# A change to a kernel

A Trainium2 kernel in raw Bass. Each change is traced through the code before it is run; then its result is given, and at the end why.

## The inputs

From the reference program:

~~~python
kernel_name = 'mk_seq_postln_d1_jaxref_r8_38e36b'
~~~

The reference program's inputs, by name, type and shape:

~~~text
L0_attn_x: float32 [32, 256, 128]
L0_attn_in_proj_w: float32 [512, 128]
L0_attn_in_proj_b: float32 [512]
L0_attn_conv_w: float32 [256, 1, 4]
L0_attn_conv_b: float32 [256]
L0_attn_A_log: float32 [256, 16]
L0_attn_B_param: float32 [256, 16]
L0_attn_C_param: float32 [256, 16]
L0_attn_log_dt: float32 [256]
L0_attn_out_proj_w: float32 [128, 256]
L0_attn_out_proj_b: float32 [128]
L0_ffn_shared_w1: float32 [256, 128]
L0_ffn_shared_w2: float32 [128, 256]
L0_ffn_expert_w1: float32 [8, 256, 128]
L0_ffn_expert_w2: float32 [8, 128, 256]
L0_ffn_router_w: float32 [8, 128]
L0_ffn_ln_gamma: float32 [128]
L0_ffn_ln_beta: float32 [128]
~~~

## The kernel

This version passes the check below. Parts that the changes do not touch are left out, as marked.

~~~python
from contextlib import ExitStack
import concourse.bass as bass
from concourse import mybir
F32 = mybir.dt.float32
I32 = mybir.dt.int32
ALU = mybir.AluOpType
ACT = mybir.ActivationFunctionType
AX = mybir.AxisListType
P = 128
BATCH, SEQ, DM = 32, 256, 128
TOK = BATCH * SEQ
DI = 256
NH = DI // P
NST = 16
L = 32
CH = SEQ // L
NC = BATCH * CH
NI = 32
TAPS = 4
BLK = 512
NBLK = TOK // BLK
BB = BLK // SEQ
CB = BLK // L
TB = BLK // P
NT = TOK // P
NE = 8
FF = 256
FH = FF // P
# ... lines 29 to 37 stand in the diff
READY = tuple(t - NE + 1 if t < NT else NPOS for t in R_TILE[1:])
FIRST = (0, *READY[:-1])
PAGES = 72
# ... lines 41 to 55 stand in the diff
            return ctx.enter_context(nc.sbuf_tensor(name, shape, dt))
        def sem(name):
            return ctx.enter_context(nc.semaphore(name))
        banks = ctx.enter_context(nc.psum_tensor("bank", [P, 4096], F32))
        bank = [banks[:, 512 * n:512 * (n + 1)] for n in range(8)]
        u_reg = sb("u_reg", [P, NH * NI * NC])
        t_reg = sb("t_reg", [P, NT * ROW])
        e_reg = sb("e_reg", [P, NH * NI * P])
        o_reg = sb("o_reg", [P, NH * NI * P])
        work = sb("work", [P, 7200])
        u_all = u_reg[:, :].rearrange("p (a h g i c) -> p a h g i c", a=HALVES, h=NH, i=NI, c=2)
        toep = t_reg[:, 0:NH * NI * P].rearrange("p (h i m) -> p h i m", h=NH, i=NI)
        enter = e_reg[:, :].rearrange("p (h i m) -> p h i m", h=NH, i=NI)
        leave = o_reg[:, :].rearrange("p (h i m) -> p h i m", h=NH, i=NI)
# ... lines 70 to 80 left out
        gate = [[work[:, 1024 + 512 * (2 * r + h):1536 + 512 * (2 * r + h)] for h in range(NH)] for r in range(2)]
        yT = [[work[:, 3072 + 512 * (2 * r + h):3584 + 512 * (2 * r + h)] for h in range(NH)] for r in range(3)]
        late = sb("late", [P, 2048])
# ... lines 84 to 105 left out
        pages_at = sb("pages_at", [P, PAGES], I32)
        ident = sb("ident", [P, P])
        decay = sb("decay", [P, NI])
        first_mask = sb("first_mask", [P, BATCH, CH])
        stats = [sb(f"stats{r}", [P, TB, 6]) for r in range(2)]
        mv = sb("mv", [P, NT, 2])
# ... lines 112 to 119 stand in the diff
        w_tap3 = logits[:, 0:4, :].rearrange("p e t -> p (e t)")
        slot = sb("slot", [P, NT], I32)
        weights_at = sb("weights_at", [P, PAGES], I32)
        sc = u_reg
        dt_ = sc[:, 0:2]
        a_ = sc[:, 8:40].rearrange("p (h n) -> p h n", h=NH)
        db = sc[:, 40:72].rearrange("p (h n) -> p h n", h=NH)
        wk = sc[:, 72:104].rearrange("p (h n) -> p h n", h=NH)
        aexp = sc[:, 104:136].rearrange("p (h n) -> p h n", h=NH)
        t_rev = sc[:, 136:168]
        t_fwd = sc[:, 168:200]
        pw_r = sc[:, 256:1280].rearrange("p (h n t) -> p h n t", h=NH, n=NST)
        pw_f = sc[:, 1280:2304].rearrange("p (h n t) -> p h n t", h=NH, n=NST)
        pw = sc[:, 256:2304]
# ... lines 134 to 146 stand in the diff
        w1T = u_reg[:, 0:GW]
        w2T = u_reg[:, GW:2 * GW]
        scales = sb("scales", [P, 96])
        WR = [FH * (1 + NE), 1 + NE]
        WD = [DM, FF]
        scale = [scales[:, 0:18], scales[:, 18:27]]
        above = [scales[:, 32:50], scales[:, 50:59]]
        below = [scales[:, 64:82], scales[:, 82:91]]
        WC = 5
# ... lines 156 to 177 left out
        rel, before, inside = part(288, 8), part(296, 8), part(304, 8)
# ... lines 179 to 182 left out
        wide8 = late[:, 512:512 + NE * MAXT].rearrange("p (e t) -> p e t", e=NE)
        lead = {n: late[:, at:at + NE * n] for n, at in ((24, 704), (20, 896))}
        e8, qv, lead2 = late[:, 1120:1128], late[:, 1128:1129], late[:, 1136:1152]
        tri = late[:, 1792:1920]
        ones = late[:, 1920:2048]
# ... lines 188 to 206 stand in the diff
        @block.sync
        def _(sp):
            for dst, src in ((logdt, log_dt), (alog, a_log), (bpar, b_par), (cpar, c_par), (w_nat, in_w_nat)):
                sp.dma_start(dst, src).then_inc(S["params_in"], 16)
            for k in range(NBLK):
# ... lines 212 to 217 stand in the diff
            for k in range(NBLK):
                if k < 2:
                    sp.wait_ge(S["a_mm"], NBLK - 1 + k)
                else:
                    sp.wait_ge(S["c_x2"], k - 1)
# ... lines 223 to 231 stand in the diff
                    n2 = nat[1].rearrange("p (e f) -> p e f", f=FF)
                    sp.dma_start(n1[:, 0, :, :], sw1.rearrange("(h p) d -> p h d", p=P)).then_inc(S["w_in1"], 16)
                    for e in range(NE):
                        sp.dma_start(n1[:, 1 + e, :, :], ew1[e].rearrange("(h p) d -> p h d", p=P)).then_inc(S["w_in1"], 16)
                    sp.wait_ge(S["b_y"], W_AT)
# ... lines 237 to 242 stand in the diff
                    if j % LOAD == 0 and j <= FIRST[b] < j + LOAD:
                        sp.wait_ge(S["r_dve"], r_at(b, 28))
                    if j == FIRST[b]:
                        sp.wait_ge(S[f"scat{b}"], 16 * TB * ROUTE[b])
                if j % LOAD == 0:
                    sp.load(page_regs, pages_at[0:1, j:j + LOAD])
                at = sp.snap(page_regs[j % LOAD], min_val=0, max_val=PAGES - 1)
                if j >= ZS:
                    sp.wait_ge(S["d_t"], (j - ZS) // LOAD + 1)
                if j >= ZN:
                    sp.wait_ge(S["d_f"], j - ZN + 1)
# ... lines 254 to 259 stand in the diff
        def _(pe):
            mm = nc.tensor.matmul
            pe.wait_ge(S["params_in"], 16 * NPAR)
            pe.wait_ge(S["w3_s"], NH)
            pe.wait_ge(S["consts"], 8)
            for h in range(NH):
                last = nc.tensor.transpose(bank[7][:, h * P:(h + 1) * P], w_nat[:, h, :], ident[:, :])
            last.then_inc(S["w3_t"], 1)
            for k in range(NBLK):
# ... lines 269 to 272 left out
                for h in range(NH):
                    mm(bank[2 * (k % 2) + h][:, :], w_in[:, h * P:(h + 1) * P], xT_sb[k % 2],
                       start=True, stop=True).then_inc(S["a_x1"], 1)
                if k == 0:
                    pe.wait_ge(S["w3_c"], 1)
                for h in range(NH):
# ... lines 279 to 287 stand in the diff
                if not peel:
                    pe.wait_ge(S["b_h"], i - 1)
                for h in range(NH):
                    last = mm(halved(bank[4 + r]), enter[:, h, bass.ds(i, 1), :].rearrange("p a m -> p (a m)"),
                              u_all[:, :, h, :, i, :],
                              start=(h == 0), stop=(h == NH - 1))
                last.then_inc(S["b_s"], 1)
            def outputs(i, r, peel, then):
# ... lines 296 to 303 left out
                for h in range(NH):
                    ov = bank[2 * r + h][:, 0:NC].rearrange("p (b c) -> p b c", c=CH)
                    last = mm(ov[:, :, 1:CH], leave[:, h, bass.ds(i, 1), :].rearrange("p a m -> p (a m)"),
# ... lines 307 to 330 left out
            def x2(k):
# ... lines 332 to 336 left out
                for h in range(NH):
                    last = mm(bank[h][:, :], w_in[:, DI + h * P:DI + (h + 1) * P], xT_sb[k % 2], start=True, stop=True)
                last.then_inc(S["c_x2"], 1)
            def out_tile(k, j):
                at = 1024 + 1024 * (k % 2) + 512 * (j // 2) + XW * (j % 2)
                return banks[:, at:at + XW]
            def project(k):
                pe.wait_ge(S["c_xb"], k + 1)
                if k == 0:
                    pe.wait_ge(S["params_late"], 16 * 5)
                    pe.wait_ge(S["g_ext"], 2)
# ... lines 348 to 355 stand in the diff
                    for h in range(NH):
                        last = mm(out_tile(k, j), yT[k % 3][h][:, cols], w_ext[:, h, :], start=False, stop=(h == NH - 1))
                last.then_inc(S["c_out"], 1)
            def count(b):
                pe.wait_ge(S["r_dve"], r_at(b, 5))
# ... lines 361 to 370 left out
            def turn_w(g):
# ... lines 372 to 375 left out
                for m in range(4):
                    last = nc.tensor.transpose(bank[7][:, m * P:(m + 1) * P], tern_block(4 * g + m)[0], ident[:, :])
# ... lines 378 to 391 left out
            def turn(g):
                if g >= 2:
                    pe.wait_ge(S["d_h"], g - 1)
                for j in range(LOAD * g, min(LOAD * (g + 1), NPOS)):
                    pe.wait_ge(S[f"d_in{j % ZS}"], 16 * (j // ZS + 1))
                    last = nc.tensor.transpose(bank[g % 2][:, j % LOAD * P:(j % LOAD + 1) * P], zs[j % ZN][:, 0:DM], ident[:, :])
                last.then_inc(S["d_t"], 1)
            def up(j):
                g, m = divmod(j, LOAD)
                pe.wait_ge(S["d_h"], g + 1)
                if j >= 3:
                    pe.wait_ge(S["d_act"], j - 2)
# ... lines 404 to 412 stand in the diff
                pe.wait_ge(S["d_act"], j + 1)
                if D_PREV[j] >= 0:
                    pe.wait_ge(S["d_f"], D_PREV[j] + 1)
                if D_BANK[j] == 6:
                    pe.wait_ge(S["r_dve"], r_at(NB - 1, 28))
                for h in range(FH):
                    mm(bank[D_BANK[j]][:, 0:DM], hs[j % 4][:, h * P:(h + 1) * P], w2T[:, h * P:(h + 1) * P],
# ... lines 420 to 426 stand in the diff
            turn(0)
            pe.wait_ge(S["c_z"], NT)
            pe.wait_ge(S["c_lg"], NBLK)
            for j in range(NPOS + 2):
                if j < NPOS:
                    up(j)
                if j % LOAD == 0 and j // LOAD + 1 < NG:
# ... lines 434 to 441 left out
        def _(act):
            af = nc.scalar.activation
# ... lines 444 to 450 left out
            def evac(k):
# ... lines 452 to 454 left out
                for h in range(NH):
                    act.wait_ge(S["a_x1"], NH * k + h + 1)
                    af(x1p[k % 2][h][:, :, TAPS - 1:], bank[2 * (k % 2) + h][:, :].rearrange("p (b t) -> p b t", b=BB),
                       ACT.Identity, bias=in_b_sb[:, h:h + 1]).then_inc(S["a_evac"], 1)
            def first_tap(k, h):
                act.wait_ge(S["a_evac"], NH * k + h + 1)
                if k:
                    act.wait_ge(S["a_add"], NH * (k - 1) + h + 1)
                af(tmp[h].rearrange("p (b t) -> p b t", b=BB), x1p[k % 2][h][:, :, 0:SEQ], ACT.Copy,
                   scale=conv_w_sb[:, h, 0:1]).then_inc(S["a_tmp"], 1)
            act.wait_ge(S["consts"], 8)
            act.wait_ge(S["tb_dve"], 7)
            act.wait_ge(S["w3_t"], 1)
            af(w_tap3, bank[7][:, 0:DI], ACT.Copy).then_inc(S["w3_c"], 1)
# ... lines 469 to 484 stand in the diff
                for h in range(NH):
                    act.wait_ge(S["a_add"], NH * k + h + 1)
                    af(acc[k % 3][h], acc[k % 3][h], ACT.Silu, bias=tap_bias[:, h:h + 1]).then_inc(S["a_silu"], 1)
# ... lines 488 to 501 stand in the diff
                    af(u_all[:, :, h, :, bass.ds(i, 1), :].rearrange("p a g x c -> p a g (x c)"), halved(bank[2 * r + h]),
                       ACT.Copy).then_inc(S["b_evac"], 1)
            with act.Fori(0, NI // 2) as j:
                b_evac(j * 2, 0)
                b_evac(j * 2 + 1, 1)
# ... lines 507 to 514 stand in the diff
                for h in range(NH):
                    af(gate[k % 2][h], bank[h][:, :], ACT.Silu, bias=in_b_sb[:, 2 + h:3 + h]).then_inc(S["c_gate"], 1)
            def add_out_bias(k):
                act.wait_ge(S[f"cT_in{k % 2}"], 16 * (k // 2 + 1))
                if k >= 3:
                    act.wait_ge(S["c_out"], k - 2)
                af(xb[k % 3], xT_sb[k % 2], ACT.Identity, bias=outb).then_inc(S["c_xb"], 1)
            def out_tile(k, j):
                at = 1024 + 1024 * (k % 2) + 512 * (j // 2) + XW * (j % 2)
                return banks[:, at:at + DM]
            def normalise(k):
# ... lines 526 to 529 left out
                for j in range(TB):
                    t = TB * k + j
                    af(z_rows[:, t, 0:DM], out_tile(k, j), ACT.Identity, bias=nb[:, t:t + 1],
                       scale=kk[:, t:t + 1]).then_inc(S["c_z"], 1)
# ... lines 534 to 567 left out
            def keep_h(g):
                act.wait_ge(S["d_t"], g + 1)
                if g >= 2:
                    act.wait_ge(S["d_up"], min(LOAD * (g - 1), NPOS))
                else:
                    act.wait_ge(S["c_ytr"], NH * NBLK)
                cols = slice(0, P * min(LOAD, NPOS - LOAD * g))
                af(hb[g % 2][:, cols], bank[g % 2][:, cols], ACT.Identity, bias=bet, scale=gam).then_inc(S["d_h"], 1)
            def hidden(j):
                act.wait_ge(S["d_up"], j + 1)
                if j >= 4:
# ... lines 579 to 590 stand in the diff
                    hidden(j)
                    if j % LOAD == 0 and j // LOAD + 1 < NG:
                        keep_h(j // LOAD + 1)
                if j == 1:
                    exponentials(NB - 1)
                if j >= LAG:
                    finish(j - LAG)
        @block.vector
        def _(dve):
            v = nc.vector
            n_tb = [0]
            def table(ins):
                ins.then_inc(S["tb_dve"], 1)
                n_tb[0] += 1
# ... lines 605 to 637 left out
            def conv(k):
# ... lines 639 to 641 left out
                for n, tap in enumerate((2, 1)):
                    for h in range(NH):
# ... lines 644 to 648 left out
                        prev = bank[4 + 2 * (k % 2) + h][:, :].rearrange("p (b t) -> p b t", b=BB) if n == 0 else av
                        v.scalar_tensor_tensor(out=av, in0=x1p[k % 2][h][:, :, tap:tap + SEQ],
                                               scalar=conv_w_sb[:, h, tap:tap + 1], in1=prev, op0=ALU.mult,
                                               op1=ALU.add).then_inc(S["a_conv"], 1)
            conv(0)
            settled()
# ... lines 655 to 665 stand in the diff
                dve.wait_ge(S["tb_zero_dve"], 2)
                for h in range(NH):
                    for q in range(4):
                        rows = slice(32 * q, 32 * q + 32)
                        v.tensor_copy(enter[rows, h, :, 32 * q + 16 * h:32 * q + 16 * h + 16],
                                      etr[rows, h, :, :].rearrange("p n i -> p i n")).then_inc(S["tb_place_dve"], 1)
            def spread(k):
# ... lines 673 to 679 stand in the diff
            for k in range(NBLK):
                if k + 1 < NBLK:
                    conv(k + 1)
# ... lines 683 to 685 left out
            def scan(i, r, peel):
                dve.wait_ge(S["b_s"], i + 1)
                dve.wait_ge(S["b_d0"], i + 1)
                if not peel:
                    dve.wait_ge(S["b_y"], i - 1)
                v.tensor_tensor_scan(states[r], decay_row[r], bank[4 + r][:, 0:NC], 0.0, ALU.mult,
                                     ALU.add).then_inc(S["b_h"], 1)
            scan(0, 0, True)
# ... lines 694 to 701 stand in the diff
            n_w = [0]
            def w_step(make):
                if n_w[0]:
# ... lines 705 to 707 left out
            def w_scale(n, c):
                cols, rows = chunk(n, c)
# ... lines 710 to 717 left out
            def w_compare(n, c, low):
                cols, rows = chunk(n, c)
# ... lines 720 to 731 left out
            for i in range(12, NI):
# ... lines 733 to 743 left out
                if i >= W_AT:
                    for n in range(2 * (i - W_AT), 2 * (i - W_AT) + 2):
                        stage, c = divmod(n, WC)
# ... lines 747 to 750 left out
                        elif stage == 3 or stage == 4:
                            w_compare(1, c, stage == 4)
            def gather(k, h):
                if k >= 3:
                    dve.wait_ge(S["c_out"], k - 2)
                v.transpose(yT[k % 3][h].rearrange("p (g c t) -> p g c t", c=2, t=L),
                            u_all[:, k // HB, h, CB // 2 * (k % HB):CB // 2 * (k % HB + 1), :, :].rearrange("p g i c -> p g c i"))\
                    .then_inc(S["c_ytr"], 1)
# ... lines 759 to 765 stand in the diff
            n_r = [0]
            def r(ins):
                ins.then_inc(S["r_dve"], 1)
                n_r[0] += 1
# ... lines 770 to 801 left out
            def place_rows(b, s):
                t0, t1 = R_TILE[b], R_TILE[b + 1]
                n = t1 - t0
                hot, run, at = (route_rows(m, b) for m in range(3))
# ... lines 806 to 859 left out
            def queue_pages(b, s):
# ... lines 861 to 873 left out
                elif s == 26:
                    r(v.tensor_tensor(queue, queue, both, ALU.add))
                    if final:
                        dve.wait_ge(S["r_dve"], n_r[0])
                        r(v.tensor_tensor(queue[:, 0:1], queue[:, 0:1], unused_q, ALU.add))
                elif s == 27:
                    r(v.tensor_scalar(diag[:, 0, :], ident[:, :], queue[:, 0:1], None, ALU.mult))
                    r(v.tensor_scalar(diag[:, 1, :], ident[:, :], queue[:, 1:2], None, ALU.mult))
                elif s == 28:
# ... lines 883 to 889 stand in the diff
                    first_choice(b, s)
                elif s <= 22:
                    place_rows(b, s)
                else:
                    queue_pages(b, s)
                assert n_r[0] == r_at(b, s), (b, s, n_r[0])
# ... lines 896 to 919 left out
            def shift_and_logits(k):
                dve.wait_ge(S["c_k"], k + 1)
                cols = slice(TB * k, TB * (k + 1))
                for n in range(2):
                    t = TB * k + 2 * n
                    ins = v.tensor_tensor(logits[:, :, t:t + 2].rearrange("p e t -> p t e"), out_pair(k, n)[:, :, DM:XW],
# ... lines 926 to 943 left out
            for k in range(NBLK):
# ... lines 945 to 948 left out
                if k + 3 < NBLK:
                    gather(k + 3, 0)
                beside(k, 10)
                if k + 3 < NBLK:
# ... lines 953 to 970 stand in the diff
                if j >= FR:
                    dve.wait_ge(S["d_y"], j - FR + 1)
                v.scalar_tensor_tensor(out=fb[j % FR], in0=zs[j % ZN][:, 0:DM], scalar=zs[j % ZN][:, DM + 2:DM + 3],
                                       in1=bank[D_BANK[j]][:, 0:DM], op0=ALU.mult, op1=ALU.add).then_inc(S["d_f1"], 1)
            def add_routed(j):
                g, m = divmod(j, LOAD)
                dve.wait_ge(S["d_f1"], j + 1)
                v.scalar_tensor_tensor(out=fb[j % FR], in0=bank[D_BANK[j]][:, DM:2 * DM],
                                       scalar=zs[j % ZN][:, DM + 1:DM + 2], in1=fb[j % FR], op0=ALU.mult,
# ... lines 980 to 1010 stand in the diff
                in_between(j, 0)
                if j >= 1:
                    row_stats(j - 1)
                in_between(j, 1)
                if j < NPOS:
                    add_routed(j)
                in_between(j, 2)
# ... lines 1018 to 1031 stand in the diff
            g.memset(work[:, 1024:3096], 0.0).then_inc(S["consts"], 1)
            g.iota(t_rev, pattern=[[-1, L]], base=L - 1, channel_multiplier=0,
                   allow_small_or_imprecise_dtypes=True).then_inc(S["consts"], 1)
            g.iota(t_fwd, pattern=[[1, L]], base=1, channel_multiplier=0,
                   allow_small_or_imprecise_dtypes=True).then_inc(S["consts"], 1)
            g.memset(ident[:, :], 0.0).then_inc(S["consts"], 1)
            g.memset(first_mask[:, :, :], 1.0).then_inc(S["consts"], 1)
            g.memset(half_neg[:, :], -0.5).then_inc(S["consts"], 1)
            g.memset(half_pos[:, :], 0.5)
            pool.wait_ge(S["consts"], 6)
            g.memset(first_mask[:, :, 0:1], 0.0).then_inc(S["consts"], 1)
            g.affine_select(out=ident[:, :], in_=ident[:, :], compare_op=ALU.not_equal, fill=1.0, base=0,
# ... lines 1044 to 1055 stand in the diff
                    pool.wait_ge(S["a_conv"], 4 * k + 2 + h + 1)
                    g.tensor_tensor(acc[k % 3][h], acc[k % 3][h], tmp[h], ALU.add).then_inc(S["a_add"], 1)
                if k < 2:
# ... lines 1059 to 1069 stand in the diff
                g.tensor_tensor(decay_row[r], first_mask[:, :, :].rearrange("p b c -> p (b c)"),
                                decay[:, bass.ds(i, 1)].broadcast_to([P, NC]), ALU.mult).then_inc(S["b_d0"], 1)
            pool.wait_ge(S["a_tr"], NH * NBLK)
            pool.wait_ge(S["consts"], 8)
# ... lines 1074 to 1104 left out
            def w_subtract(m):
                n, c = divmod(m, WC)
                cols, rows = chunk(n, c)
                pool.wait_ge(S["w_q"], W_LOW[n] + c + 1)
                g.tensor_tensor(tern[n][:, cols], tern[n][:, cols], nat[n][:, cols], ALU.subtract)\
                    .then_inc(S["w_sub"], 1)
            for i in range(26, NI):
                multipliers(i, i % 2, False)
                w_subtract(i - 26)
# ... lines 1114 to 1123 stand in the diff
            def widths(b):
                pool.wait_ge(S["r_dve"], r_at(b, 2))
# ... lines 1126 to 1133 stand in the diff
            def sort_rows(b, first, last):
                if first == 0:
                    pool.wait_ge(S["r_dve"], r_at(b, 22))
                    pool.wait_ge(S["r_sinv"], b + 1)
                    pool.wait_ge(S["c_z"], R_TILE[b + 1])
                    pool.wait_ge(S["r_cst"], 13)
                for t in range(R_TILE[b] + first, R_TILE[b] + last):
                    g.indirect_dma_start(sorted_rows, bass.IndirectOffsetOnAxis(ap=slot[:, t:t + 1], axis=0),
# ... lines 1142 to 1190 stand in the diff
def kernel(**inputs):
    import numpy as np
    import concourse.bacc as bacc
    from concourse.bass_utils import run_bass_kernel_spmd as run
    a = {k: np.asarray(v) for k, v in inputs.items()}
    rows = np.ascontiguousarray(a["L0_attn_x"].reshape(TOK, DM))
# ... lines 1197 to 1216 left out
~~~

## The check

Each version is built for the chip and then run in the instruction-level simulator with its race detector on. The run must end, and the outputs must be finite and agree with the reference within bounds. A version can fail by a data race, a semaphore race, a deadlock, NaN or inf, wrong values, a read of memory that it has not written, or a refusal by the build. The simulator fills memory that was never written with NaN and refuses most reads of bytes that still belong to an earlier tile. The race detector takes semaphore waits and drains, with what follows from them, as order. Queue order serves between TensorE's matmuls and transposes, except in the row-tile case below; on another engine it does not order a compute instruction's write after an earlier compute instruction's read, whatever the distance. It also counts as data races, when nothing orders them, two engines on one PSUM bank and 32-partition quadrant, reads included; two matmuls from different row tiles of one tiling mode into one bank and quadrant; and two Pool instructions in which different Q7 cores both read or both write the same 16 partitions, the cores being counted from each operand's start partition. A wait on an engine's compute instruction covers its earlier compute instructions. Most reads of SBUF or PSUM bytes last written under another tensor's name are refused, padding included.

## Change 1, to the kernel above

~~~diff
--- before.py
+++ after.py
@@ -29,9 +29,9 @@
 ROW = DM + 3
 HALVES = 2
 HB = NBLK // HALVES
-ROUTE = (6, 5, 5)
+ROUTE = (5, 5, 6)
 NB = len(ROUTE)
-R_BLK = (0, 6, 11, 16)
+R_BLK = (0, 5, 10, 16)
 R_TILE = tuple(TB * k for k in R_BLK)
 MAXT = TB * max(ROUTE)
 NPOS = NT + NE - 1
@@ -41,15 +41,19 @@
 EPS = 1e-5
 LOAD = 4
 NG = (NPOS + LOAD - 1) // LOAD
-ZN = 32
+ZN = 48
 ZS = 8
+WS = 8
 YR = 24
-FR = 12
+FR = 20
+ROOTS = (0, 8, 16, 24, 32, 40, 48, 56, 64, 68, NPOS)
+NR = len(ROOTS) - 1
 XW = DM + NE
 FILL = PAGES // 4
 def build(nc, xT, in_wT, in_w_nat, in_b, conv_w, conv_b, a_log, b_par, c_par, log_dt, out_wT, out_w_nat, out_b,
           sw1, sw2, ew1, ew2, routerT, gamma, beta, out):
     sorted_rows = nc.dram_tensor("sorted_rows", (PAGES * P, ROW), F32).ap()
+    expert_w = nc.dram_tensor("expert_w", (NE * P, 2 * FF), F32).ap().rearrange("(e p) f -> p e f", p=P)
     sorted_slots = sorted_rows.rearrange("(j p) w -> p j w", p=P)
     with ExitStack() as ctx:
         def sb(name, shape, dt=F32):
@@ -112,8 +116,9 @@
         var_a = [sb(f"var_a{r}", [P, TB]) for r in range(2)]
         kk = sb("kk", [P, NT])
         nb = sb("nb", [P, NT])
-        mv_d = [sb(f"mv_d{r}", [P, LOAD, 2]) for r in range(4)]
-        norm = [sb(f"norm{r}", [P, 3, LOAD]) for r in range(4)]
+        mv_d = [late[:, 1152 + 16 * r:1168 + 16 * r].rearrange("p (m s) -> p m s", s=2) for r in range(3)]
+        norm = [late[:, 1200 + 40 * r:1240 + 40 * r].rearrange("p (i m) -> p i m", i=5) for r in range(3)]
+        stats_d = late[:, 1320:1344].rearrange("p (m s) -> p m s", m=LOAD)
         half_neg = sb("half_neg", [P, TB])
         half_pos = sb("half_pos", [P, MAXT])
         logits = sb("logits", [P, NE, NT])
@@ -134,13 +139,13 @@
         esrc = sc[:, 2304:3328].rearrange("p (h n t) -> p h n t", h=NH, n=NST)
         ksrc = sc[:, 3328:4352].rearrange("p (h n t) -> p h n t", h=NH, n=NST)
         kpad = sc[:, 4352:4480].rearrange("p (h t) -> p h t", h=NH)
-        windows = [bass.AP(sc[:, :].tensor, 4352 + 64 * h, [[NH * NI * NC, P], [1, L], [1, L]]) for h in range(NH)]
+        windows = [bass.AP(sc[:, :].tensor, 4352 + 64 * h + L - 1, [[NH * NI * NC, P], [-1, L], [1, L]]) for h in range(NH)]
         osrc = sc[:, 4480:6528].rearrange("p (h t s) -> p h t s", h=NH, s=32)
         dsrc = sc[:, 6528:6560]
         w_nat = sc[:, 11328:11584].rearrange("p (h m) -> p h m", h=NH)
-        ttr = sc[:, 8256:10304].rearrange("p (h t i) -> p h t i", h=NH, i=NI)
+        ttr = sc[:, 8256:10304].rearrange("p (h i t) -> p h i t", h=NH, i=NI)
         etr = sc[:, 10304:11328].rearrange("p (h n i) -> p h n i", h=NH, i=NI)
-        otr = late[:, :].rearrange("p (h t i) -> p h t i", h=NH, i=NI)
+        otr = late[:, :].rearrange("p (h i t) -> p h i t", h=NH, i=NI)
         GW = (1 + NE) * FF
         nat = [work[:, 4700:4700 + GW], t_reg[:, 0:GW]]
         tern = [e_reg[:, 4096:4096 + GW], o_reg[:, 4096:4096 + GW]]
@@ -188,19 +193,20 @@
         zs = [e_reg[:, ROW * r:ROW * (r + 1)] for r in range(ZN)]
         hb = [u_reg[:, 8192 + 512 * r:8704 + 512 * r] for r in range(2)]
         hs = [u_reg[:, 9216 + 512 * r:9728 + 512 * r] for r in range(4)]
-        ws = [u_reg[:, 11264 + 512 * r:11776 + 512 * r].rearrange("p (m f) -> p m f", m=2) for r in range(4)]
+        ws = [u_reg[:, (11264 if r < 4 else FF - 4 * 512) + 512 * r:][:, 0:512].rearrange("p (m f) -> p m f", m=2)
+              for r in range(WS)]
         yt = [u_reg[:, 13312 + 128 * r:13440 + 128 * r] for r in range(YR)]
         fb = [u_reg[:, 4608 + 128 * r:4736 + 128 * r] for r in range(FR)]
         fill = work[:, 2048:2048 + FILL * ROW].rearrange("p (j w) -> p j w", w=ROW)
         S = {n: sem(n) for n in (
-            "params_in", "params_late", "consts", "tb_act", "tb_dve", "w3_s", "w3_t", "w3_c", "a_tmp", "a_add", "tb_zero", "tb_zero_dve", "tb_place_act", "tb_place_dve", "tb_place_pool",
+            "params_in", "params_late", "consts", "tb_act", "tb_dve", "w3_s", "w3_t", "w3_c", "a_tmp", "a_add", "tb_zero", "tb_zero_dve", "tb_place_toep", "tb_place_dve", "tb_place_leave",
             "xT_in0", "xT_in1", "a_x1", "a_mm", "a_evac", "a_conv", "a_silu", "a_tr",
             "b_s", "b_y", "b_h", "b_d0", "b_evac", "g_in", "g_cen", "g_x", "g_mm", "g_ext",
-            "cT_in0", "cT_in1", "c_x2", "c_gate", "c_ytr", "c_mul_p", "c_mul_v", "c_xb", "c_out",
+            "cT_in0", "cT_in1", "c_x2", "c_gate", "c_ytr", "c_mul", "c_xb", "c_out",
             "c_st", "c_ag", "c_u", "c_k", "c_nb", "c_lg", "c_z",
             "r_dve", "r_exp", "r_pe", "r_cst", "r_sinv", "fill_in", "unused", *(f"scat{b}" for b in range(NB)),
             "w_in1", "w_in2", "w_q", "w_sub", "w_s", "w_t", "w_c",
-            *(f"d_in{r}" for r in range(ZS)), "d_t", "d_h", "d_w", "d_up", "d_act", "d_o", "d_f1", "d_f", "d_st", "d_ag", "d_u", "d_rs", "d_nb", "d_y",
+            *(f"d_in{r}" for r in range(ZS)), "d_t", "d_h", "w_out", *(f"d_w{r}" for r in range(WS)), "d_up", "d_act", "d_o", "d_f1", "d_f", "d_st", "d_ag", "d_rt", "d_nb", "d_y",
             *(f"d_sc{m}" for m in range(YR)))}
         NPAR = 9
         block = ctx.enter_context(nc.Block())
@@ -212,6 +218,17 @@
                 if k >= 2:
                     sp.wait_ge(S["a_mm"], k - 1)
                 sp.dma_start(xT_sb[k % 2], xT[:, k * BLK:(k + 1) * BLK]).then_inc(S[f"xT_in{k % 2}"], 16)
+                for n in range(2 * (k - 3), 2 * (k - 2)) if 3 <= k < 7 else (k + 1,) if 7 <= k < 15 else ():
+                    h, q = divmod(n % 8, 4)
+                    rows = slice(32 * q, 32 * q + 32)
+                    if n == 0:
+                        sp.wait_ge(S["tb_dve"], TB_TR)
+                    if n < 8:
+                        sp.wait_ge(S["tb_zero"], 3 if h == 0 else 4)
+                        sp.dma_start(toep[rows, h, :, 32 * q:32 * q + 32], ttr[rows, h, :, :]).then_inc(S["tb_place_toep"], 16)
+                    else:
+                        sp.wait_ge(S["tb_zero"], 6)
+                        sp.dma_start(leave[rows, h, :, 32 * q:32 * q + 32], otr[rows, h, :, :]).then_inc(S["tb_place_leave"], 16)
                 if k == 1:
                     for dst, src in ((w_ext[:, :, 0:DM], out_wT), (w_rt[:, :], routerT), (gam, gamma), (bet, beta), (outb, out_b)):
                         sp.dma_start(dst, src).then_inc(S["params_late"], 16)
@@ -223,9 +240,13 @@
                     sp.wait_ge(S["c_xb"], k - 1)
                 sp.dma_start(xT_sb[k % 2], xT[:, k * BLK:(k + 1) * BLK]).then_inc(S[f"cT_in{k % 2}"], 16)
                 if k == 0:
-                    sp.wait_ge(S["tb_place_act"], 16 - O_POOL)
-                    sp.wait_ge(S["tb_place_pool"], O_POOL)
+                    sp.wait_ge(S["tb_place_leave"], 16 * 8)
                     sp.dma_start(w_o_nat, out_w_nat).then_inc(S["g_in"], 16)
+                if k in (13, 15):
+                    m = (k - 13) // 2
+                    sp.wait_ge(S["w_c"], 5 if m == 0 else 9)
+                    sp.dma_start(expert_w[:, :, FF * m:FF * (m + 1)], (w1T, w2T)[m][:, FF:].rearrange("p (e f) -> p e f", f=FF))\
+                        .then_inc(S["w_out"], 16)
                 if k == 1:
                     sp.wait_ge(S["a_tr"], NH * NBLK)
                     n1 = nat[0].rearrange("p (e h d) -> p e h d", h=FH, d=DM)
@@ -237,6 +258,17 @@
                     sp.dma_start(n2[:, 0, :], sw2).then_inc(S["w_in2"], 16)
                     sp.dma_start(n2[:, 1:, :], ew2.rearrange("e d f -> d e f")).then_inc(S["w_in2"], 16)
             page_regs = [sp.alloc_register(f"page{n}") for n in range(LOAD)]
+            expert_regs = [sp.alloc_register(f"expert{n}") for n in range(LOAD)]
+            def fetch(j):
+                if j == 0:
+                    sp.wait_ge(S["w_out"], 16 * 2)
+                if j % LOAD == 0:
+                    sp.load(expert_regs, weights_at[0:1, j:j + LOAD])
+                at = sp.snap(expert_regs[j % LOAD], min_val=0, max_val=NE - 1)
+                if j >= WS:
+                    sp.wait_ge(S["d_o"], j - WS + 1)
+                sp.dma_start(ws[j % WS].rearrange("p (a m) f -> p a (m f)", a=1), expert_w[:, bass.ds(at, 1), :])\
+                    .then_inc(S[f"d_w{j % WS}"], 16)
             sp.wait_ge(S["w_t"], 9)
             for j in range(NPOS):
                 for b in range(NB):
@@ -254,6 +286,10 @@
                     sp.wait_ge(S[f"d_sc{(j - ZN) % YR}"], 16 * ((j - ZN) // YR + 1))
                 sp.dma_start(zs[j % ZN].rearrange("p (a w) -> p a w", a=1), sorted_slots[:, bass.ds(at, 1), :])\
                     .then_inc(S[f"d_in{j % ZS}"], 16)
+                if j >= AHEAD:
+                    fetch(j - AHEAD)
+            for j in range(NPOS - AHEAD, NPOS):
+                fetch(j)
             for m in range(YR):
                 sp.wait_ge(S[f"d_sc{m}"], 16 * len(range(m, NPOS, YR)))
         @block.tensor
@@ -279,9 +315,9 @@
                     last = mm(bank[4 + 2 * (k % 2) + h][:, :], w_tap3[:, h * P:(h + 1) * P], xT_sb[k % 2],
                               start=True, stop=True)
                 last.then_inc(S["a_mm"], 1)
-            pe.wait_ge(S["tb_place_act"], 16 - O_POOL)
+            pe.wait_ge(S["tb_place_toep"], 16 * 8)
             pe.wait_ge(S["tb_place_dve"], 8)
-            pe.wait_ge(S["tb_place_pool"], O_POOL)
+            pe.wait_ge(S["tb_place_leave"], 16 * 8)
             pe.wait_ge(S["a_tr"], NH * NBLK)
             pe.wait_ge(S["a_evac"], NH * NBLK)
             def chunk_states(i, r, peel):
@@ -348,8 +384,7 @@
                 if k >= 2:
                     pe.wait_ge(S["c_z"], TB * (k - 1))
                     pe.wait_ge(S["c_lg"], k - 1)
-                pe.wait_ge(S["c_mul_p"], k + 1)
-                pe.wait_ge(S["c_mul_v"], k + 1)
+                pe.wait_ge(S["c_mul"], k + 1)
                 for j in range(TB):
                     cols = slice(j * P, (j + 1) * P)
                     mm(out_tile(k, j), xb[k % 3][:, cols], x_ext[:, :], start=True, stop=False)
@@ -404,9 +439,9 @@
                 moving = hb[g % 2][:, m * P:(m + 1) * P]
                 for h in range(FH):
                     mm(bank[2 + j % 3][:, h * P:(h + 1) * P], w1T[:, h * P:(h + 1) * P], moving, start=True, stop=True)
-                pe.wait_ge(S["d_w"], j + 1)
+                pe.wait_ge(S[f"d_w{j % WS}"], 16 * (j // WS + 1))
                 for h in range(FH):
-                    last = mm(bank[2 + j % 3][:, FF + h * P:FF + (h + 1) * P], ws[j % 4][:, 0, h * P:(h + 1) * P], moving,
+                    last = mm(bank[2 + j % 3][:, FF + h * P:FF + (h + 1) * P], ws[j % WS][:, 0, h * P:(h + 1) * P], moving,
                               start=True, stop=True)
                 last.then_inc(S["d_up"], 1)
             def down(j):
@@ -420,7 +455,7 @@
                        start=(h == 0), stop=(h == FH - 1))
                 for h in range(FH):
                     last = mm(bank[D_BANK[j]][:, DM:2 * DM], hs[j % 4][:, FF + h * P:FF + (h + 1) * P],
-                              ws[j % 4][:, 1, h * P:(h + 1) * P], start=(h == 0), stop=(h == FH - 1))
+                              ws[j % WS][:, 1, h * P:(h + 1) * P], start=(h == 0), stop=(h == FH - 1))
                 last.then_inc(S["d_o"], 1)
             pe.wait_ge(S["w_c"], 9)
             pe.wait_ge(S["c_gate"], NH * NBLK)
@@ -469,16 +504,6 @@
             evac(0)
             for h in range(NH):
                 first_tap(0, h)
-            def place(n):
-                h, q = divmod(n % 8, 4)
-                rows = slice(32 * q, 32 * q + 32)
-                if n < 8:
-                    af(toep[rows, h, :, 32 * q:32 * q + 32],
-                       ttr[rows, h, :, :].rearrange("p t i -> p i t")[:, :, ::-1],
-                       ACT.Copy).then_inc(S["tb_place_act"], 1)
-                else:
-                    af(leave[rows, h, :, 32 * q:32 * q + 32], otr[rows, h, :, :].rearrange("p t i -> p i t"),
-                       ACT.Copy).then_inc(S["tb_place_act"], 1)
             for k in range(NBLK):
                 if k + 1 < NBLK:
                     evac(k + 1)
@@ -488,14 +513,6 @@
                 if k + 1 < NBLK:
                     for h in range(NH):
                         first_tap(k + 1, h)
-                if 1 <= k <= 4:
-                    act.wait_ge(S["tb_zero"], 3 if k <= 2 else 4)
-                    act.wait_ge(S["tb_dve"], TB_TR)
-                    place(2 * k - 2)
-                    place(2 * k - 1)
-                elif 5 <= k < 5 + 8 - O_POOL:
-                    act.wait_ge(S["tb_zero"], 6)
-                    place(8 + O_POOL + k - 5)
             def b_evac(i, r):
                 act.wait_ge(S["b_y"], i + 1)
                 for h in range(NH):
@@ -507,8 +524,7 @@
             def gates(k):
                 act.wait_ge(S["c_x2"], k + 1)
                 if k >= 2:
-                    act.wait_ge(S["c_mul_p"], k - 1)
-                    act.wait_ge(S["c_mul_v"], k - 1)
+                    act.wait_ge(S["c_mul"], k - 1)
                 elif k == 0:
                     act.wait_ge(S["b_y"], NI)
                     act.wait_ge(S["fill_in"], 16 * (PAGES // FILL))
@@ -579,12 +595,13 @@
                     act.wait_ge(S["d_o"], j - 3)
                 af(hs[j % 4], bank[2 + j % 3][:, :], ACT.Silu).then_inc(S["d_act"], 1)
             def finish(j):
-                g, m = divmod(j, LOAD)
-                act.wait_ge(S["d_nb"], g + 1)
+                n = max(i for i in range(NR) if ROOTS[i] <= j)
+                m = j - ROOTS[n]
+                act.wait_ge(S["d_nb"], n + 1)
                 if j >= YR:
                     act.wait_ge(S[f"d_sc{j % YR}"], 16 * (j // YR))
-                af(yt[j % YR], fb[j % FR], ACT.Identity, bias=norm[g % 4][:, 2, m:m + 1],
-                   scale=norm[g % 4][:, 1, m:m + 1]).then_inc(S["d_y"], 1)
+                af(yt[j % YR], fb[j % FR], ACT.Identity, bias=norm[n % 3][:, 4, m:m + 1],
+                   scale=norm[n % 3][:, 2, m:m + 1]).then_inc(S["d_y"], 1)
             keep_h(0)
             for j in range(NPOS + LAG):
                 if j < NPOS:
@@ -655,11 +672,11 @@
             for h in range(NH):
                 table(v.tensor_reduce(kpad[:, h, 0:L], ksrc[:, h, :, :].rearrange("p n t -> p t n"), AX.X, ALU.add))
                 table(v.transpose(etr[:, h, :, :].rearrange("p n i -> p (n i)"), esrc[:, h, :, :].rearrange("p n t -> p (n t)")))
-                table(v.transpose(otr[:, h, :, :].rearrange("p t i -> p (t i)"), osrc[:, h, :, :].rearrange("p t s -> p (t s)")))
+                table(v.transpose(otr[:, h, :, :].rearrange("p i t -> p t i"), osrc[:, h, :, :]))
             table(v.transpose(decay[:, :], dsrc))
             settled()
             for h in range(NH):
-                table(v.transpose(ttr[:, h, :, :], windows[h]))
+                table(v.transpose(ttr[:, h, :, :].rearrange("p i t -> p t i"), windows[h]))
             assert n_tb[0] == TB_TR, n_tb[0]
             settled()
             def place_enter():
@@ -673,7 +690,7 @@
                 dve.wait_ge(S["a_silu"], NH * (k + 1))
                 if k == HB:
                     dve.wait_ge(S["tb_place_dve"], 8)
-                    dve.wait_ge(S["tb_place_act"], 8)
+                    dve.wait_ge(S["tb_place_toep"], 16 * 8)
                 for h in range(NH):
                     v.transpose(u_all[:, k // HB, h, CB // 2 * (k % HB):CB // 2 * (k % HB + 1), :, :].rearrange("p g i c -> p g c i"),
                                 acc[k % 3][h].rearrange("p (g c t) -> p g c t", c=2, t=L)).then_inc(S["a_tr"], 1)
@@ -694,8 +711,7 @@
             scan(1, 1, True)
             dve.wait_ge(S["params_late"], 16 * 5)
             v.tensor_scalar(w_g[:, :], w_rt[:, :], gam, None, ALU.mult).then_inc(S["g_cen"], 1)
-            dve.wait_ge(S["tb_place_act"], 16 - O_POOL)
-            dve.wait_ge(S["tb_place_pool"], O_POOL)
+            dve.wait_ge(S["tb_place_leave"], 16 * 8)
             v.tensor_scalar(center, ident[:, :], 1.0 / DM, None, ALU.subtract).then_inc(S["g_cen"], 1)
             v.tensor_copy(beta_cols, bet.broadcast_to([P, P])).then_inc(S["g_cen"], 1)
             v.tensor_copy(x_ext[:, 0:DM], ident[:, :]).then_inc(S["g_x"], 1)
@@ -759,7 +775,8 @@
             def gate_mul(k):
                 dve.wait_ge(S["c_gate"], NH * (k + 1))
                 dve.wait_ge(S["c_ytr"], NH * (k + 1))
-                v.tensor_tensor(yT[k % 3][1], yT[k % 3][1], gate[k % 2][1], ALU.mult).then_inc(S["c_mul_v"], 1)
+                rows, gates = (ap[:, at:at + NH * BLK] for ap, at in ((work, 3072 + NH * BLK * (k % 3)), (work, 1024 + NH * BLK * (k % 2))))
+                v.tensor_tensor(rows, rows, gates, ALU.mult).then_inc(S["c_mul"], 1)
             def out_pair(k, n):
                 at = 1024 + 1024 * (k % 2) + 512 * n
                 return banks[:, at:at + 2 * XW].rearrange("p (j w) -> p j w", w=XW)
@@ -883,7 +900,7 @@
                     dve.wait_ge(S["r_pe"], 2 * b + 2)
                     q = slice(FIRST[b], PAGES if final else READY[b])
                     r(v.tensor_scalar(pages_at[:, q], bank[6][:, q], float(P), None, ALU.mult))
-                    r(v.tensor_scalar(weights_at[:, q], bank[6][:, P + q.start:P + q.stop], float(P * FF), None, ALU.mult))
+                    r(v.tensor_scalar(weights_at[:, q], bank[6][:, P + q.start:P + q.stop], float(P), None, ALU.mult))
             def route(b, s):
                 dve.wait_ge(S["r_dve"], n_r[0])
                 if s <= 5:
@@ -953,18 +970,6 @@
                     gather(k + 3, 1)
                 beside(k, 11)
                 shift_and_logits(k)
-            at_regs = [dve.alloc_register(f"weights_at{n}") for n in range(LOAD)]
-            def fetch(j):
-                if j % LOAD == 0:
-                    for b in range(NB):
-                        if j <= FIRST[b] < j + LOAD:
-                            dve.wait_ge(S["r_dve"], r_at(b, 28))
-                    dve.load(at_regs, weights_at[0:1, j:j + LOAD])
-                at = dve.snap(at_regs[j % LOAD], min_val=0, max_val=(NE - 1) * FF)
-                if j >= 4:
-                    dve.wait_ge(S["d_o"], j - 3)
-                routed = u_reg[:, FF:FF + 2 * GW].rearrange("p (m x) -> p m x", m=2)
-                v.tensor_copy(ws[j % 4], routed[:, :, bass.ds(at, FF)]).then_inc(S["d_w"], 1)
             def add_shared(j):
                 g, m = divmod(j, LOAD)
                 dve.wait_ge(S["d_o"], j + 1)
@@ -980,31 +985,51 @@
                                        op1=ALU.add).then_inc(S["d_f"], 1)
             def row_stats(j):
                 dve.wait_ge(S["d_f"], j + 1)
-                v.bn_stats(stats[j // LOAD % 2][:, j % LOAD, :], fb[j % FR]).then_inc(S["d_st"], 1)
+                if j >= LOAD:
+                    dve.wait_ge(S["d_ag"], j - LOAD + 1)
+                v.bn_stats(stats_d[:, j % LOAD, :], fb[j % FR]).then_inc(S["d_st"], 1)
             def row_moments(j):
-                g, m = divmod(j, LOAD)
+                n = max(i for i in range(NR) if ROOTS[i] <= j)
+                if n >= 3 and j == ROOTS[n]:
+                    dve.wait_ge(S["d_y"], ROOTS[n - 2])
                 dve.wait_ge(S["d_st"], j + 1)
-                v.bn_aggr(mv_d[g % 4][:, m, :], stats[g % 2][:, m, :]).then_inc(S["d_ag"], 1)
-            def variances(g):
-                if g >= 4:
-                    dve.wait_ge(S["d_y"], LOAD * (g - 3))
-                dve.wait_ge(S["d_ag"], min(LOAD * (g + 1), NPOS))
-                v.tensor_scalar(norm[g % 4][:, 0, :], mv_d[g % 4][:, :, 1], EPS, None, ALU.add).then_inc(S["d_u"], 1)
-            def shifts(g):
-                dve.wait_ge(S["d_rs"], g + 1)
-                v.scalar_tensor_tensor(out=norm[g % 4][:, 2, :], in0=mv_d[g % 4][:, :, 0], scalar=-1.0,
-                                       in1=norm[g % 4][:, 1, :], op0=ALU.mult, op1=ALU.mult).then_inc(S["d_nb"], 1)
-            dve.wait_ge(S["w_c"], 9)
-            for j in range(4):
-                fetch(j)
+                v.bn_aggr(mv_d[n % 3][:, j - ROOTS[n], :], stats_d[:, j % LOAD, :]).then_inc(S["d_ag"], 1)
+            def row_root(n, step):
+                size = ROOTS[n + 1] - ROOTS[n]
+                x, h, y, t, shift = (norm[n % 3][:, i, 0:size] for i in range(5))
+                if step == 0:
+                    dve.wait_ge(S["d_ag"], ROOTS[n + 1])
+                else:
+                    dve.wait_ge(S["d_rt"], RT_STEPS * n + step)
+                if step == 0:
+                    ins = v.tensor_scalar(x, mv_d[n % 3][:, 0:size, 1], EPS, None, ALU.add)
+                elif step == 1:
+                    ins = v.tensor_scalar(h.bitcast(I32), x.bitcast(I32), 1, None, ALU.arith_shift_right)
+                elif step == 2:
+                    ins = v.tensor_scalar(y.bitcast(I32), h.bitcast(I32), -1.0, float(0x5f3759df), ALU.mult, ALU.add)
+                elif step < RT_STEPS and step % 3 == 0:
+                    ins = v.tensor_tensor(h, x, y, ALU.mult)
+                elif step < RT_STEPS and step % 3 == 1:
+                    ins = v.scalar_tensor_tensor(out=t, in0=h, scalar=-0.5, in1=y, op0=ALU.mult, op1=ALU.mult)
+                elif step < RT_STEPS:
+                    ins = v.scalar_tensor_tensor(out=y, in0=t, scalar=1.5, in1=y, op0=ALU.add, op1=ALU.mult)
+                if step < RT_STEPS:
+                    ins.then_inc(S["d_rt"], 1)
+                else:
+                    v.scalar_tensor_tensor(out=shift, in0=mv_d[n % 3][:, 0:size, 0], scalar=-1.0, in1=y, op0=ALU.mult,
+                                           op1=ALU.mult).then_inc(S["d_nb"], 1)
             for stage in range(6):
                 route(NB - 1, stage)
             def in_between(j, m):
-                stage = 6 + 5 * j + m
+                stage = 6 + 4 * j + m
                 if stage <= 27:
                     route(NB - 1, stage)
                 elif j == 9 and m == 2:
                     route(NB - 1, 28)
+                for n in range(NR - 2):
+                    step = 4 * (j - ROOTS[n + 1]) + m - 3
+                    if 0 <= step <= RT_STEPS:
+                        row_root(n, step)
             for j in range(NPOS + 1):
                 if j < NPOS:
                     add_shared(j)
@@ -1018,14 +1043,9 @@
                 if j >= 1:
                     row_moments(j - 1)
                 in_between(j, 3)
-                if j % LOAD == 2 and j > LOAD:
-                    shifts(j // LOAD - 1)
-                if j + 4 < NPOS:
-                    fetch(j + 4)
-                in_between(j, 4)
-                if j and (j % LOAD == 0 or j == NPOS):
-                    variances((j - 1) // LOAD)
-            shifts(NG - 1)
+            for n in range(NR - 2, NR):
+                for step in range(RT_STEPS + 1):
+                    row_root(n, step)
         @block.gpsimd
         def _(pool):
             g = nc.gpsimd
@@ -1044,12 +1064,6 @@
                             pattern=[[-1, P]], channel_multiplier=1).then_inc(S["consts"], 1)
             for ap in (kpad, osrc):
                 g.memset(ap, 0.0).then_inc(S["tb_zero"], 1)
-            def place(n):
-                h, q = divmod(n, 4)
-                rows = slice(32 * q, 32 * q + 32)
-                g.tensor_copy(leave[rows, h, :, 32 * q:32 * q + 32],
-                              otr[rows, h, :, :].rearrange("p t i -> p i t")).then_inc(S["tb_place_pool"], 1)
-                pool.wait_ge(S["tb_place_pool"], n + 1)
             for k in range(NBLK):
                 for h in range(NH):
                     pool.wait_ge(S["a_tmp"], NH * k + h + 1)
@@ -1059,11 +1073,6 @@
                     g.memset(toep[:, k, :, :], 0.0).then_inc(S["tb_zero"], 1)
                 elif k < 4:
                     g.memset(leave[:, k - 2, :, :], 0.0).then_inc(S["tb_zero"], 1)
-                if k % 3 == 2 and 1 <= k // 3 <= O_POOL:
-                    pool.wait_ge(S["tb_zero"], 6)
-                    pool.wait_ge(S["tb_dve"], TB_TR)
-                    pool.wait_ge(S["a_add"], NH * (k + 1))
-                    place(k // 3 - 1)
             def multipliers(i, r, peel):
                 if not peel:
                     pool.wait_ge(S["b_h"], i - 1)
@@ -1114,10 +1123,6 @@
             for m in range(NI - 26, 2 * WC):
                 w_subtract(m)
             pool.wait_ge(S["fill_in"], 16 * (PAGES // FILL))
-            def multiply(k):
-                pool.wait_ge(S["c_gate"], NH * (k + 1))
-                pool.wait_ge(S["c_ytr"], NH * (k + 1))
-                g.tensor_tensor(yT[k % 3][0], yT[k % 3][0], gate[k % 2][0], ALU.mult).then_inc(S["c_mul_p"], 1)
             def root(k):
                 pool.wait_ge(S["c_u"], k + 1)
                 g.tensor_tensor(kk[:, TB * k:TB * (k + 1)], var_a[k % 2][:, :], half_neg[:, :], ALU.pow).then_inc(S["c_k"], 1)
@@ -1126,8 +1131,7 @@
                 n = TB * ROUTE[b]
                 g.tensor_tensor(z_rows[:, R_TILE[b]:R_TILE[b + 1], DM + 2], ratio[:, 0:n], half_pos[:, 0:n],
                                 ALU.pow).then_inc(S["r_sinv"], 1)
-            multiply(0)
-            multiply(1)
+            pool.wait_ge(S["b_y"], NI)
             pool.wait_ge(S["w_sub"], 2 * WC)
             g.iota(z_rows[:, :, DM:DM + 1].bitcast(I32).rearrange("p t a -> p (t a)"), pattern=[[P, NT]], base=0,
                    channel_multiplier=1).then_inc(S["r_cst"], 1)
@@ -1142,49 +1146,36 @@
                                          z_rows[:, t, :], None).then_inc(S[f"scat{b}"], 16)
             for k in range(NBLK):
                 root(k)
-                if k + 2 < NBLK:
-                    multiply(k + 2)
                 for b in range(NB - 1):
                     if k == R_BLK[b + 1]:
                         widths(b)
-                if k >= NBLK - 8:
-                    sort_rows(0, 3 * (k - NBLK + 8), 3 * (k - NBLK + 9))
+                if 7 <= k < 13:
+                    sort_rows(0, 3 * (k - 7), 3 * (k - 6))
+                elif k == 13:
+                    sort_rows(0, 18, 20)
+                    sort_rows(1, 0, 1)
+                elif k > 13:
+                    sort_rows(1, 3 * k - 41, 3 * k - 38)
             def scatter(j):
                 pool.wait_ge(S["d_y"], j + 1)
                 g.indirect_dma_start(out, bass.IndirectOffsetOnAxis(ap=zs[j % ZN][:, DM:DM + 1].bitcast(I32), axis=0),
                                      yt[j % YR], None).then_inc(S[f"d_sc{j % YR}"], 16)
-            def row_root(n):
-                pool.wait_ge(S["d_u"], n + 1)
-                g.tensor_tensor(norm[n % 4][:, 1, :], norm[n % 4][:, 0, :], half_neg[:, :], ALU.pow).then_inc(S["d_rs"], 1)
-            sort_rows(1, 0, 13)
-            row_root(0)
-            sort_rows(1, 13, 20)
-            row_root(1)
+            sort_rows(1, 7, 20)
             widths(2)
-            row_root(2)
-            sort_rows(2, 0, 5)
-            sent, done = 0, 5
-            for n in range(3, NG + 1):
-                for j in range(sent, D_SENT[n]):
-                    scatter(j)
-                sent = D_SENT[n]
-                if n < NG:
-                    row_root(n)
-                if done < 20:
-                    more = min(done + 4, 20)
-                    sort_rows(2, done, more)
-                    done = more
+            sort_rows(2, 0, 24)
+            for j in range(NPOS):
+                scatter(j)
 TB_TR = 21
-O_POOL = 2
 R_STEPS = (2, 2, 2, 2, 1, 1, 1, 2, 3, 1, 1, 1, 1, 1, 1, 2, 2, 2, 2, 2, 2, 3, 3, 1, 2, 3, 1, 2, 2)
 def r_at(b, s):
     more = (s >= 25) + (s >= 26) if b == NB - 1 else 0
     return 2 + b * sum(R_STEPS) + sum(R_STEPS[:s + 1]) + more
 D_BANK = [(5, 7)[j % 2] if j < 10 else 5 + j % 3 for j in range(NPOS)]
 D_PREV = [max((i for i in range(j) if D_BANK[i] == D_BANK[j]), default=-1) for j in range(NPOS)]
-D_SENT = [0, 0, 0, 2, 4, 6, 8, 11, 17, 23, 29, 35, 41, 47, 52, 56, 60, 64, NPOS]
+RT_STEPS = 12
+AHEAD = 4
 TURN_AT = 5
-LAG = 9
+LAG = 14
 G_AT = 12
 W_AT = 18
 W_LOW = (8 + 5, 8 + 5 + 5 + 8 + 5)
~~~

### Trace

1. Hunks in order.
- ROUTE becomes (5,5,6), so R_TILE=(0,20,40,64), READY=(13,33,71), FIRST=(0,13,33). MAXT stays 24 and NPOS stays 71.
- ZN 48, WS 8, FR 20, ROOTS; DRAM `expert_w`.
- `mv_d`, `norm` and `stats_d` move into `late` 1152:1344.
- `windows`, `ttr` and `otr` change layout.
- `ws` has 8 slots, four of them in u_reg 256:2304. Semaphores are renamed.
- SP places toep and leave by DMA, writes `expert_w`, and fetches weights.
- PE waits follow the new names; ACT `place` is removed; `finish` is indexed by ROOTS.
- DVE: new transposes, a joined gate_mul, weights_at times P, `row_root`, and `fetch` removed.
- Pool: placement, multiply and row_root are removed; the sort schedule changes; LAG is 14.

2. Layout of ttr. The old block t read kpad[t+c], and the placement reversed t. The new window starts at 4352+64h+31 with step -1, so block t reads kpad[31-t+c], which is the old block 31-t. The output view "p i t -> p t i" writes each 32-wide block with step 32 along i. `ttr[rows, h, i, t]` therefore equals the old reversed view. The lowest address is 4352+64h, inside kpad. For otr the blocks are equal and only storage order changes. Strided transpose outputs already occur in `spread`.

3. Placement DMAs. k=3..6 give n=0..7 and k=7..14 give n=8..15. Each semaphore ends at 8*16=128, and every wait asks for 128, so several DMAs in flight on one semaphore do no harm. Could the destination memset still be running? Pool raises tb_zero to 3 and 4 with toep and to 6 with leave; the SP waits are 3, 4 and 6. Could SP hang at k=3 on `tb_dve` TB_TR? xT 0..3 are already issued and the tables follow conv(0), so DVE needs nothing later from SP.

4. ttr lies in u_reg 8256:10304, which spread(8) begins to overwrite. DVE waits `tb_place_toep` 128 at k==HB; SP issued the last at k=6, which needs a_mm 5. w_nat (11328) is overwritten by spread(14), and the a_silu wait carries ACT's earlier w3_t wait. otr in `late`: `center` and w_o_nat wait for leave 128. Pool's other `late` writers are in omitted lines.

5. expert_w. w_c>=5 covers 20 transposed blocks and w1T needs 18; w_c>=9 covers all 36. Is the k=13 wait a cycle? The turn_w calls are not printed; TURN_AT=5 is consistent with g=4 well before block 14. fetch(0) waits w_out 32, which protects ws[4..7] laid over w1T 256:2304. PE keeps reading only 0:256 of w1T and 2304:2560 of w2T.

6. ws[0..3] occupies 11264:13312, where gathers 14 and 15 read u_all (h=0, g 56..63 is 11776:12288). DVE used to write these slots in its own stream; now SP does. fetch(0) runs at main j=4, after `scat0` 320. The last two scat0 tiles come from pool k=13 after root(13), which waits c_u 14. gather(15) is issued in DVE iteration 12, before shift_and_logits(12), so c_u 14 covers it, provided the omitted line producing c_u(13) sits in iteration 13.

7. Fetch slots. fetch(8) waits d_o>=1, after up(0) and down(0). d_w0 then goes to 32 and up(8) waits 16*2. weights_at: load 12..15 runs at main j=16, after the j=12 wait on r_at(1,28); load 32 comes after the j=32 wait on r_at(2,28); load 68..71 is in the tail, and columns up to 71 are written. The factor P in place of P*FF turns expert*FF into expert, with maximum 7. The `p a (m f)` view is contiguous.

8. zs reaches 48*131=6288 in e_reg (8192), over tern[0], after `w_t` 9. fb reaches 4608+2560=7168, below hb at 8192. For j>=48, reuse waits d_f and d_sc. Any further occupants of fb 6144:7168 and of late 1152:1344 would stand in left-out lines; lead2 ends exactly at 1152 and tri starts at 1792.

9. row_root. For n=0, step 0 falls at j=8, m=3, after row_moments(7); steps 1..12 follow through j=11, m=3. n=7 runs at j=64..67; n=8 and 9 run after the loop. d_rt waits 12n+step, exactly the increments made before it. Newton: h=xy, t=-0.5hy, y=(t+1.5)y, three times. The shift works on int32 bits; the fp32 rounding of the seed costs tens of units, removed by the iterations. finish reads rows 2 (y) and 4 (shift).

10. Reuse modulo 3: row_moments(24) waits d_y 8, so ACT has consumed root 0, and that implies d_nb, closing mv_d too. n=9 waits d_y 56: finish(55) is in ACT iteration 69 and needs d_up 70, while DVE at j=69 has already issued add_routed(69). No cycle. stats_d waits d_ag j-3. finish(R) runs at ACT iteration R+14, root R needs DVE j=R+11, and hidden(R+11) is earlier. fb at j=R+20 waits finish(R).

11. gate_mul: slices 3072+1024*(k%3) and 1024+1024*(k%2) are both halves exactly; c_gate and c_ytr for both halves are awaited and PE waits c_mul. The removed Pool multiply carried the c_gate and c_ytr waits. Could the z_rows iota meet toep or nat[1]? `b_y` NI ends the toep reads and w_sub 2*WC ends the nat[1] reads.

12. Sort counts. b=0: 18 at k=7..12 plus 2 = 20. b=1: 1+3+3+13 = 20. b=2: 24. SP waits 320, 320, 384. sort_rows(0) stands at R_BLK+2 as before; sort_rows(1) at +3. sort_rows(2) waits stage 22, at DVE j=4, m=0, needing d_o 5; pages 8..11 belong to b=0, so PE gets there. The scatters start later, and ACT first needs one at finish(24).

13. Stage 27 moves from DVE j=4 to j=5, m=1, needing down(5) in PE iteration 7. The PE line that serves stage 28 is omitted; DVE's wait at j=9, m=2 and PE's need at down(10) leave iterations 8 to 11 for it. Nothing printed shows a cycle.

14. Weighing: every printed access closes. The riskiest new access is SP's DMA write of ws[0..3] over u_all, closed by `scat0` behind root(13)'s c_u wait. The remaining risks are omitted occupants of `late` and u_reg and the PE slot for stage 28. The forecast is a pass.

Verdict before the run: it passes the check (chance of passing: 73 in 100).

### Result

The version passed the check. It also gave the right result on a Trainium2 chip.

## Why change 1 passed

A near version failed with a data race:

~~~text
RaceCondition: Single-core race (core 0)
WRITE(t_reg) without proper synchronization with prior op READ(t_reg) which is PE instruction #253, but this WRITE is only synchronized with PE instructions through #250.
Prior Instruction I-1822 :  PE Matmult wait:S[b_evac]>=58 out=[dt.float32@bank_set:[[4096, 128], [1, 256]]] in=[dt.float32@u_reg_set+60:[[16384, 128], [8192, 2], [64, 64], [1, 2]], dt.float32@t_reg_set+3840:[[8384, 128], [1, 128]]] start_tensor_calc=True stop_tensor_calc=False tile_size=(128, 128) tile_position=(0, 0) 
[cut]
~~~

From that version to this one:

~~~diff
--- before.py
+++ after.py
@@ -1132,4 +1132,5 @@
                 g.tensor_tensor(z_rows[:, R_TILE[b]:R_TILE[b + 1], DM + 2], ratio[:, 0:n], half_pos[:, 0:n],
                                 ALU.pow).then_inc(S["r_sinv"], 1)
+            pool.wait_ge(S["b_y"], NI)
             pool.wait_ge(S["w_sub"], 2 * WC)
             g.iota(z_rows[:, :, DM:DM + 1].bitcast(I32).rearrange("p t a -> p (t a)"), pattern=[[P, NT]], base=0,
~~~

The place most easily broken is Pool's first write into `z_rows`. Removing `multiply(0)` and `multiply(1)` also removed their `c_gate` wait. In the kernel before the change that wait carried order: ACT's `gates(0)` waits `b_y` at `NI` before it can raise `c_gate`, so Pool reached the iota only after PE's last `toep` read. The new version restates this directly with `pool.wait_ge(S["b_y"], NI)`.

The near version lacks only that line. Its message names a PE read at `t_reg_set+3840`, which is 30*128: `toep` at h=0, i=30. The unsynchronized write is likely the iota that follows, since the message as cut names no writer. The `z_rows` definition is left out. If it starts at column 0 of `t_reg`, tile 29 writes column 128+131*29=3927, inside 3840:3968.

Pool's remaining waits reach less far. `multipliers(31)` waits `b_h` 30, hence the scan of i=29 and `b_s` 30, which reaches `chunk_states` of i=29 and not the outputs of i=30. `w_sub` counts Pool's own subtractions; these wait `w_q` on DVE steps whose loop is left out in part, and the message shows that all the waits together reach PE only through #250, short of this read at #253. The deciding rule, from the checker's description and the message, is that a write after another engine's read needs a wait reaching that read, and a wait on an engine's compute instruction covers its earlier compute instructions. A skill page agrees that engines synchronize only through semaphores.

The trace in hindsight. Step 11 decided it: "`b_y` NI ends the toep reads", beside the note that the removed Pool multiply carried the `c_gate` and `c_ytr` waits. It did not say that `c_gate` had carried `b_y` through `gates(0)`, and step 14 ranked the `ws` write over `u_all` as riskier. Steps 4, 5, 6, 8 and 13 leaned on left-out lines: `late` writers, the `turn_w` calls, the place of `c_u`, other occupants of `late` and `u_reg`, and the PE part of stage 28. The pass and the correct chip result leave none of these as a failure in this version, though they show none of the unseen lines.

To carry over. When a block is removed from an engine's stream, list what its waits implied through other engines, and check that the next write into a reused buffer still has a wait reaching the buffer's last reader.
